# A change to a kernel

A Trainium2 kernel in raw Bass. Each change is traced through the code before it is run; then its result is given, and at the end why.

## The inputs

From the reference program:

~~~python
kernel_name = 'mk_prb_d1_jaxref_r8_b21353'
_drawn_inputs = setup_inputs
def setup_inputs(seed: int=0):
    np.random.seed(seed)
    _w = jnp.asarray
    def _L0_attn_setup():
        import jax, jax.numpy as jnp
        import numpy as np
        import math
        N_EMBED = 256
        N_HEAD = 16
        HEAD_DIM = N_EMBED // N_HEAD // 2
        LAYER = 2
        LAMBDA_INIT = 0.8 - 0.6 * math.exp(-0.3 * (LAYER - 1))
        B, T = (2, 256)
        EPS = 1e-05
        def _causal_sdpa(q, k, v):
            Tq = q.shape[2]
            scale = 1.0 / math.sqrt(q.shape[-1])
            scores = jnp.einsum('bhqd,bhkd->bhqk', q, k) * scale
            mask = jnp.tril(jnp.ones((Tq, Tq), dtype=bool))
            scores = jnp.where(mask, scores, -jnp.inf)
            probs = jax.nn.softmax(scores, axis=-1)
            return jnp.einsum('bhqk,bhkv->bhqv', probs, v)
        key = jax.random.key(seed)
        ks = jax.random.split(key, 7)
        s = 1.0 / math.sqrt(N_EMBED)
        return {'x': jax.random.normal(ks[0], (B, T, N_EMBED), dtype=jnp.float32), 'Wqkv': jax.random.normal(ks[1], (N_EMBED, 3 * N_EMBED), dtype=jnp.float32) * s, 'Wproj': jax.random.normal(ks[2], (N_EMBED, N_EMBED), dtype=jnp.float32) * s, 'lambda_q1': jax.random.normal(ks[3], (HEAD_DIM,), dtype=jnp.float32) * 0.1, 'lambda_k1': jax.random.normal(ks[4], (HEAD_DIM,), dtype=jnp.float32) * 0.1, 'lambda_q2': jax.random.normal(ks[5], (HEAD_DIM,), dtype=jnp.float32) * 0.1, 'lambda_k2': jax.random.normal(ks[6], (HEAD_DIM,), dtype=jnp.float32) * 0.1}
    _L0_attn_in = _L0_attn_setup()
    def _L0_ffn_setup():
        import jax, jax.numpy as jnp
        import numpy as np
        BF16 = jnp.bfloat16
        E4M3 = jnp.float8_e4m3fn
        FEATURES = 256
        HIDDEN = 1024
        B, S = (4, 256)
        def _qdot(x, w, out_dtype=BF16):
            return jnp.dot(x.astype(E4M3), w.astype(E4M3), preferred_element_type=out_dtype)
        key = jax.random.key(seed)
        k1, k2, k3 = jax.random.split(key, 3)
        x = jax.random.normal(k1, (B, S, FEATURES), dtype=BF16)
        w_gating = jax.random.normal(k2, (2, FEATURES, HIDDEN), dtype=jnp.float32) / np.sqrt(FEATURES)
        w_linear = jax.random.normal(k3, (HIDDEN, FEATURES), dtype=jnp.float32) / np.sqrt(HIDDEN)
        return {'x': x, 'w_gating': w_gating, 'w_linear': w_linear}
    _L0_ffn_in = _L0_ffn_setup()
    _d = {'L0_attn_x': _L0_attn_in['x'], 'L0_attn_Wqkv': _L0_attn_in['Wqkv'], 'L0_attn_Wproj': _L0_attn_in['Wproj'], 'L0_attn_lambda_q1': _L0_attn_in['lambda_q1'], 'L0_attn_lambda_k1': _L0_attn_in['lambda_k1'], 'L0_attn_lambda_q2': _L0_attn_in['lambda_q2'], 'L0_attn_lambda_k2': _L0_attn_in['lambda_k2'], 'L0_ffn_w_gating': _L0_ffn_in['w_gating'], 'L0_ffn_w_linear': _L0_ffn_in['w_linear']}
    _x0 = _d['L0_attn_x']
    _d['L0_attn_x'] = jax.random.normal(jax.random.fold_in(jax.random.key(seed), 1), (1, 1024, 256), dtype=_x0.dtype)
    del _x0
    return _d
def setup_inputs(seed=0):
    import zlib
    import numpy as np
    out = dict(_drawn_inputs(seed))
    spreads = {}
    factors = {'L0_attn_lambda_k1': 41.885, 'L0_attn_lambda_q2': 6.881, 'L0_attn_lambda_k2': 4.014}
    for name, (base, spread) in spreads.items():
        noise = np.random.default_rng([zlib.crc32(name.encode()), seed]).standard_normal(out[name].shape)
        drawn = base * np.exp(spread * noise) if base else spread * noise
        out[name] = jnp.asarray(drawn.astype(out[name].dtype))
    for name, factor in factors.items():
        out[name] = (out[name] * factor).astype(out[name].dtype)
    return out
~~~

## The kernel

This version passes the check below. Parts that the changes do not touch are left out, as marked.

~~~python
import math
from contextlib import ExitStack
import concourse.bass as bass
from concourse import mybir
ALU = mybir.AluOpType
ACT = mybir.ActivationFunctionType
AX_X = mybir.AxisListType.X
F32 = mybir.dt.float32
BF16 = mybir.dt.bfloat16
FP8 = mybir.dt.float8e4
I32 = mybir.dt.int32
P = 128
T = 1024
C = 256
TB = T // P
KC = C // P
HEADS = 16
DK = 8
DV = 16
HG = 4
J = 4
BR = 2
HID = 1024
HC = HID // P
HALF = 512
NPART = 3
ROWS = NPART * NPART * DK
ROWS_M = ROWS + NPART
VW = 32
UNIT = 3 * HALF
# ... lines 31 to 33 left out
SCALE = 1.0 / math.sqrt(DK)
NEG = -3.0e38
MARGIN = 1.02
SAFE = 40.0
PIECES = [
    [(0, 4, 0, 0), (3, 1, 384, 512), (1, 3, 128, 640), (0, 4, 512, 1024)],
    [(1, 4, 512, 0), (2, 4, 512, 512), (3, 4, 512, 1024)],
# ... lines 41 to 67 stand in the diff
    def __init__(self, eng, sem):
        self.eng, self.sem, self.base, self.n = eng, sem, 0, 0
    def mark(self, ins):
        ins.then_inc(self.sem, 1)
        self.n += 1
    def wait(self):
        self.eng.wait_ge(self.sem, self.base + self.n)
    def step(self, ins):
        self.mark(ins)
        self.wait()
# ... lines 78 to 83 left out
def diff_attention_ffn_kernel(nc, x, w_qkv, w_proj, lq1, lk1, lq2, lk2, w_gating, w_linear, out):
    x_rows = x[0].rearrange("(b p) c -> p b c", p=P)
    out_rows = out[0].rearrange("(b p) c -> p b c", p=P)
    with ExitStack() as ctx:
        def sb(name, shape, dt):
            return ctx.enter_context(nc.sbuf_tensor(name, shape, dt))
        def sem(name):
            return ctx.enter_context(nc.semaphore(name))
        ps = ctx.enter_context(nc.psum_tensor("ps", [P, 8, HALF], F32))
        probs = sb("probs", [P, STEPS, UNIT], F32)
        arena = probs[:, :, :].rearrange("p s u -> p (s u)")
        taken = [0]
        def early(words):
            at = taken[0]
# ... lines 98 to 100 left out
        w_gate = early(2 * KC * HID).rearrange("p (g k h) -> p g k h", g=2, k=KC)
        w_lin = early(HC * C).rearrange("p (c n) -> p c n", c=HC)
        parts = early(4 * NPART * T // 2).bitcast(BF16).rearrange("p (i a t) -> p i a t", i=4, a=NPART)
        max_rest = early(2 * T)[0:32, :].rearrange("p (a t) -> p a t", a=2)
        w_q = early(KC * 3 * C).rearrange("p (k n) -> p k n", k=KC)
        xn = early(TB * C).rearrange("p (b c) -> p b c", b=TB)
        hidden16 = arena[:, STEPS * UNIT - HC * T // 2:STEPS * UNIT].bitcast(BF16).rearrange(
            "p (c t) -> p c t", c=HC)
        hidden = sb("hidden", [P, HC, T], FP8)
        squares = sb("squares", [P, 4, T], BF16)
        x_sb = sb("x_sb", [P, TB, C], F32)
        xn_t = sb("xn_t", [P, KC, T], F32)
        x8 = sb("x8", [P, KC, T], FP8)
        w_gate8 = sb("w_gate8", [P, 2, KC, HID], FP8)
        w_lin8 = sb("w_lin8", [P, HC, C], FP8)
        w_p = sb("w_p", [P, 2, C], F32)
        lam_in = sb("lam_in", [P, 4, DK], F32)
        lam_w = sb("lam_w", [P, 16], F32)
        lam_junk = sb("lam_junk", [P, 2, DK], F32)
        neg_lam = sb("neg_lam", [P, 1], F32)
        stats = sb("stats", [P, TB, 6], F32)
        mean_var = sb("mean_var", [P, TB, 2], F32)
# ... lines 123 to 131 stand in the diff
        q_st = sb("q_st", [P, BR, J, T], BF16)
        k_st = sb("k_st", [P, BR, J, T], BF16)
        causal = sb("causal", [P, T], BF16)
        max_junk = sb("max_junk", [P, 2, T], BF16)
        picks = sb("picks", [P, BR, HG * BR * J], BF16)
        k_most = sb("k_most", [32, 4], F32)
        most = sb("most", [32, 2, 32], F32)
        flag = sb("flag", [1, 2], I32)
        max_now = sb("max_now", [P, BR, TB, J], F32)
        max_all = sb("max_all", [P, TB, HG * BR * J], F32)
        max_parts = sb("max_parts", [32, NPART, T], BF16)
# ... lines 143 to 145 left out
        diff_now = sb("diff_now", [P, 32, DV], F32)
        square = sb("square", [P, 32, DV], F32)
        ss_now = sb("ss_now", [P, 32], F32)
        newton = sb("newton", [P, 4, 32], F32)
        halved = sb("halved", [P, 32], I32)
# ... lines 151 to 160 stand in the diff
            "ident_set", "causal_set", "ones_set", "v_cleared", "v_ones"))
        dve_own, pool_own, act_own = sem("dve_own"), sem("pool_own"), sem("act_own")
        pool_went_on, dve_went_on = sem("pool_went_on"), sem("dve_went_on")
        dve_general = sem("dve_general")
        var_ready, root_ready, xn_ready, xt_ready, xt_out, x8_ready = (sem(n) for n in (
            "var_ready", "root_ready", "xn_ready", "xt_ready", "xt_out", "x8_ready"))
        qk_ready, hi_ready, rest_ready, mid_ready, low_ready = (sem(n) for n in (
            "qk_ready", "hi_ready", "rest_ready", "mid_ready", "low_ready"))
        v_ready, v_out = sem("v_ready"), sem("v_out")
        parts_written = [sem("parts_written0"), sem("parts_written1")]
        w8_ready, up_ready, gelu_ready, hidden_ready, down_ready, ffn_out, res_ready = (sem(n) for n in (
            "w8_ready", "up_ready", "gelu_ready", "hidden_ready", "down_ready", "ffn_out", "res_ready"))
        dots_ready, lam_exp, lam_ready = sem("dots_ready"), sem("lam_exp"), sem("lam_ready")
        st_in = [sem("stack0_in"), sem("stack1_in")]
        row_scores, row_taken, max_ready, max_t, m_written = (sem(n) for n in (
            "row_scores", "row_taken", "max_ready", "max_t", "m_written"))
        row_st_in = [sem("row_stack0_in"), sem("row_stack1_in")]
        again_in = [sem("again0_in"), sem("again1_in")]
        picks_set, squared, norms_ready, bound_ready, flag_ready, max_split, zeros_set = (sem(n) for n in (
            "picks_set", "squared", "norms_ready", "bound_ready", "flag_ready", "max_split", "zeros_set"))
        scores_ready, exp_done, masked = sem("scores_ready"), sem("exp_done"), sem("masked")
# ... lines 182 to 199 stand in the diff
            sp.dma_start(q_st[ROWS:ROWS_M, br, :, :],
                         m_dram[bass.ds(hg * (BR * J) + br * J, J)].rearrange("h a t -> a h t")
# ... lines 202 to 209 stand in the diff
                for k in range(KC):
                    sp.dma_start(w_gate[:, g, k, :], w_gating[g, k * P:(k + 1) * P, :]).then_inc(wg_in, 16)
            for n, v in enumerate((lq1, lk1, lq2, lk2)):
                sp.dma_start(lam_in[:, n, :], v.partition_broadcast(P)).then_inc(lam_in_s, 16)
            sp.dma_start(w_lin, w_linear.rearrange("(c p) n -> p c n", p=P)).then_inc(wl_in, 16)
            for j in range(J):
                for e in range(2):
# ... lines 217 to 233 stand in the diff
                for br in range(BR):
                    sp.wait_ge(st_in[br], 64)
                    sp.sem_inc(row_st_in[br], 64)
                with sp.Fori(1, HG) as i:
                    for br in range(BR):
                        sp.wait_ge(row_scores, i * (BR * J * TB) + (br - 1) * J * TB)
                        load_stack(sp, i, br, row_st_in, False)
                sp.wait_ge(row_scores, HG * BR * J * TB)
                for br in range(BR):
                    load_stack(sp, 0, br, again_in, False)
                for br in range(BR):
                    sp.wait_ge(again_in[br], 64)
                sp.wait_ge(max_split, 1)
            sp.dma_start(m_dram, max_parts[:, :, :]).then_inc(m_written, 16)
            sp.wait_ge(m_written, 16)
            for br in range(BR):
                load_m(sp, 0, br)
            with sp.Fori(1, HG) as i:
                for br in range(BR):
                    sp.wait_ge(scores_ready, i * (BR * STEPS) + (br - 1) * STEPS)
                    load_stack(sp, i, br, st_in, True)
            for b in range(TB // 2):
                sp.wait_ge(y_added, b + 1)
                sp.dma_start(out_rows[:, 2 * b:2 * b + 2, :], y[:, 2 * b:2 * b + 2, :]).then_inc(y_out, 16)
            sp.wait_ge(y_out, 64)
        @block.gpsimd
        def _(pool):
            own = Own(pool, pool_own)
            own.step(pool.memset(ident[:, :], 0.0))
            pool.affine_select(out=ident[:, :], in_=ident[:, :], pattern=[[-1, P]], compare_op=ALU.not_equal,
                               fill=1.0, base=0, channel_multiplier=1).then_inc(ident_set, 1)
            pool.wait_ge(ident_set, 1)
            pool.memset(k_st[64:96, :, :, :], 1.0).then_inc(ones_set, 1)
            pool.wait_ge(ones_set, 1)
            own.step(pool.memset(v_all[:, :, :, :], 0.0))
            pool.memset(v_all[:, :, :, :].rearrange("p g b (j w) -> p (g b j) w", j=J)[:, :, DV:DV + 1], 1.0
                        ).then_inc(v_ones, 1)
            own.step(pool.memset(picks[:, :, :], 0.0))
            for br in range(BR):
                v = picks[:, br, :].rearrange("p (g s j) -> p g s j", g=HG, s=BR)[:, :, br, :]
                own.step(pool.memset(v, 1.0))
                own.step(pool.affine_select(out=v, in_=v, pattern=[[-J * DK, HG], [-DK, J]], compare_op=ALU.is_ge,
                                            fill=0.0, base=0, channel_multiplier=1))
                pool.affine_select(out=v, in_=v, pattern=[[J * DK, HG], [DK, J]], compare_op=ALU.is_ge,
                                   fill=0.0, base=DK - 1, channel_multiplier=-1).then_inc(picks_set, 1)
                pool.wait_ge(picks_set, br + 1)
            own.step(pool.memset(causal[:, :], 0.0))
# ... lines 281 to 288 stand in the diff
            with pool.Fori(0, HG * BR) as g:
                for n in range(STEPS):
                    if not DIAGONALS[n // J]:
                        continue
                    pool.wait_ge(exp_done, g * STEPS + n + 1)
                    pool.sem_inc(pool_went_on, 1)
                    for at, stride, count in DIAGONALS[n // J]:
                        blocks, pattern = probs[:, n, at:at + P], [[1, P]]
                        if count > 1:
                            blocks = probs[:, n, at:at + stride * count].rearrange(
                                "p (k s) -> p k s", k=count)[:, :, 0:P]
                            pattern = [[0, count], [1, P]]
                        ins = pool.affine_select(out=blocks, in_=blocks, pattern=pattern, compare_op=ALU.is_ge,
                                                 fill=0.0, base=0, channel_multiplier=-1)
                    ins.then_inc(masked, 1)
            for h in range(2):
                pool.wait_ge(ffn_out, h + 1)
                pool.tensor_tensor(x_sb[:, 4 * h:4 * h + 4, :].rearrange("p b c -> p (b c)"),
# ... lines 307 to 330 stand in the diff
                if u > 0:
                    mid(act, u - 1)
            mid(act, 7)
            act.wait_ge(v_ones, 1)
            for b in range(TB):
                act.wait_ge(v_ready, b // 2 + 1)
# ... lines 337 to 354 stand in the diff
            with act.Fori(0, HG * BR) as g:
                for n in range(STEPS):
                    act.wait_ge(scores_ready, g * STEPS + n + 1)
                    if n == 9:
                        act.wait_ge(hidden_cast, HC)
                    act.activation(probs[:, n, :], ps[:, 3 * (n % 2):3 * (n % 2) + 3, :].rearrange(
# ... lines 361 to 365 left out
            for h in range(2):
                act.wait_ge(down_ready, h + 1)
                act.activation(ffn[:, h, :], ps[:, 2 * h:2 * h + 2, :].rearrange("p b n -> p (b n)"), ACT.Copy
                               ).then_inc(ffn_out, 1)
        def bound(dve, own):
            dve.wait_ge(norms_ready, 1)
            q2 = ps[0:32, 0:2, :].rearrange("p b n -> p (b n)")
            own.step(dve.tensor_reduce(k_most[:, 0:1], ps[0:32, 2:4, :].rearrange("p b n -> p (b n)"), AX_X, ALU.max))
            dve.wait_ge(zeros_set, 1)
            dve.tensor_scalar(max_parts[:, 0, :], q2, k_most[:, 0:1], -0.5 * MARGIN, ALU.add, ALU.mult
                              ).then_inc(bound_ready, 1)
            dve.wait_ge(bound_ready, 1)
            own.step(dve.tensor_reduce(most[:, 0, 0:1], max_parts[:, 0, :], AX_X, ALU.min))
            own.step(dve.transpose(most[:, 1, :], most[:, 0, :]))
            own.step(dve.tensor_reduce(k_most[0:1, 2:3], most[0:1, 1, :], AX_X, ALU.min))
            own.step(dve.tensor_scalar(k_most[0:1, 3:4], k_most[0:1, 2:3], -SAFE / SCALE, -1.0,
                                       ALU.is_ge, ALU.mult))
            dve.tensor_scalar(flag[0:1, 0:1], k_most[0:1, 3:4], 1.0, None, ALU.add).then_inc(flag_ready, 1)
        @block.vector
        def _(dve):
# ... lines 386 to 392 stand in the diff
                    own.mark(dve.bn_aggr(mean_var[:, b, :], stats[:, b, :]))
                own.wait()
                dve.tensor_scalar(rstd[:, 0, 4 * h:4 * h + 4], mean_var[:, 4 * h:4 * h + 4, 1], EPS, None, ALU.add
                                  ).then_inc(var_ready, 1)
            stats_of(0)
            for h in range(2):
                dve.wait_ge(root_ready, h + 1)
                own.step(dve.reciprocal(rstd[:, 2, 4 * h:4 * h + 4], rstd[:, 1, 4 * h:4 * h + 4]))
                for b in range(4 * h, 4 * h + 4):
                    dve.tensor_scalar(xn[:, b, :], x_sb[:, b, :], mean_var[:, b, 0:1], rstd[:, 2, b:b + 1],
                                      ALU.subtract, ALU.mult).then_inc(xn_ready, 1)
# ... lines 404 to 424 stand in the diff
                dve.tensor_tensor(rest[:, u % 2, :], ps[:, (4 + u) % 8, :],
                                  parts[:, i, 0, h * HALF:(h + 1) * HALF], ALU.subtract).then_inc(rest_ready, 1)
# ... lines 427 to 454 stand in the diff
            dve.wait_ge(hidden_ready, len(FFN))
            for c in range(HC):
                dve.tensor_copy(hidden[:, c, :], hidden16[:, c, :], saturate=False).then_inc(hidden_cast, 1)
            dve.wait_ge(flag_ready, 1)
            with dve.If(dve.value_load(flag[0:1, 0:1], min_val=0, max_val=1) == 1):
# ... lines 460 to 462 left out
                with dve.Fori(0, HG) as i:
                    for br in range(BR):
                        for j in range(J):
                            for b in range(TB):
                                w = (br * J + j) * TB + b
                                keys = P * (b + 1)
                                dve.wait_ge(row_scores, i * (BR * J * TB) + w + 1)
                                dve.wait_ge(row_taken, i * (BR * J * TB) + w + 1)
                                dve.sem_inc(dve_went_on, 1)
                                dve.tensor_tensor_reduce(
                                    out=max_junk[:, w % 2, 0:keys],
                                    in0=ps[:, 2 * (w % 2):2 * (w % 2) + 2, :].rearrange("p b n -> p (b n)")[:, 0:keys],
                                    in1=causal[:, T - keys:T], scale=1.0, scalar=NEG, op0=ALU.add, op1=ALU.max,
                                    accum_out=max_now[:, br, b, j:j + 1]).then_inc(row_taken, 1)
                        dve.wait_ge(row_taken, i * (BR * J * TB) + (br + 1) * J * TB + 2)
# ... lines 478 to 487 left out
            dve.wait_ge(v_out, TB)
            for h in range(2):
                dve.tensor_copy(v_now[:, 4 * h:4 * h + 4, :], v_all[:, 0, 4 * h:4 * h + 4, :]).then_inc(v_set[h], 1)
            for h in range(2):
                dve.sem_inc(o_taken[h], 1)
            def take(i, br, h, last):
                dve.wait_ge(o_ready[h], i * BR + br + 1)
                dve.transpose(o_t[:, br, 16 * h:16 * h + 16, :].rearrange("p b w -> p (b w)"), ps[:, 6 + h, :]
                              ).then_inc(o_taken[h], 1)
                if br == 1 and not last:
                    dve.tensor_copy(v_now[:, 4 * h:4 * h + 4, :],
                                    v_all[:, bass.ds(i + 1, 1), 4 * h:4 * h + 4, :]).then_inc(v_set[h], 1)
            def divide(i, br, h, b):
                dve.wait_ge(o_taken[h], i * BR + br + 2)
# ... lines 502 to 518 left out
            def finish(i):
                for br in range(BR):
                    take(i, br, 0, False)
                    take(i, br, 1, False)
                    dve.wait_ge(o_taken[0], i * BR + br + 2)
# ... lines 524 to 527 left out
                for _ in range(3):
                    own.step(dve.scalar_tensor_tensor(ms_sum, root, -0.5, root, ALU.mult, ALU.mult))
                    own.step(dve.tensor_tensor(u, ms_sum, ms, ALU.mult))
                    own.step(dve.scalar_tensor_tensor(root, u, 1.5, root, ALU.add, ALU.mult))
                own.step(scale_by_root(i, both))
            def finish_last(i):
                halves = [slice(0, 16), slice(16, 32)]
# ... lines 535 to 540 left out
                for h in range(2):
                    dve.wait_ge(rms_ready, h + 1)
                    own.step(dve.reciprocal(root[:, halves[h]], u[:, halves[h]]))
                    own.step(scale_by_root(i, halves[h]))
                    dve.transpose(out_t[:, 1, h * HALF:(h + 1) * HALF],
                                  fin[:, halves[h], 2:4, :].rearrange("p b g d -> p b (g d)")).then_inc(out_t_ready, 1)
            with dve.Fori(0, HG - 1) as i:
                own.enter(i, 4 + 4 + 2 + 9 + 1)
                finish(i)
                own.leave(HG - 1)
            dve.transpose(out_t[:, 0, :], fin[:, :, 0:2, :].rearrange("p b g d -> p b (g d)")).then_inc(out_t_ready, 1)
            finish_last(HG - 1)
            for b in range(TB // 2):
                dve.wait_ge(res_ready, b // 2 + 1)
                dve.wait_ge(y_ready, b + 1)
                dve.tensor_tensor(y[:, 2 * b:2 * b + 2, :].rearrange("p b c -> p (b c)"), ps[:, 4 + b, :],
                                  x_sb[:, 2 * b:2 * b + 2, :].rearrange("p b c -> p (b c)"), ALU.add
                                  ).then_inc(y_added, 1)
        @block.tensor
        def _(pe):
            pe.wait_ge(ident_set, 1)
            def transposes(h):
                for b in range(4 * h, 4 * h + 4):
                    pe.wait_ge(xn_ready, b + 1)
                    for k in range(KC):
                        ins = pe.transpose(ps[:, 2 * h + k, (b % 4) * P:(b % 4 + 1) * P],
                                           xn[:, b, k * P:(k + 1) * P], ident[:, :])
                ins.then_inc(xt_ready, 1)
# ... lines 569 to 579 stand in the diff
            for b in range(TB):
                pe.wait_ge(rest_ready, b // 2 + 1)
                for k in range(KC):
                    ins = pe.matmul(ps[:, 4 + b // 2, (b % 2) * C:(b % 2 + 1) * C],
                                    xn_t[:, k, b * P:(b + 1) * P], w_q[:, k, 2 * C:3 * C],
# ... lines 585 to 620 stand in the diff
                        for j in range(J):
                            for b in range(TB):
                                w = (br * J + j) * TB + b
                                pe.wait_ge(row_taken, i * (BR * J * TB) + w + 1)
                                for h in range(b // 4 + 1):
                                    n = min(HALF, P * (b + 1) - h * HALF)
                                    ins = pe.matmul(ps[:, 2 * (w % 2) + h, 0:n], q_st[0:ROWS, br, j, b * P:(b + 1) * P],
                                                    k_st[0:ROWS, br, j, h * HALF:h * HALF + n], start=True, stop=True)
                                ins.then_inc(row_scores, 1)
                pe.wait_ge(max_ready, HG * BR)
                for b in range(TB):
                    ins = pe.transpose(ps[0:32, 4 + b // 4, (b % 4) * P:(b % 4 + 1) * P], max_all[:, b, :], ident[:, :])
                ins.then_inc(max_t, 1)
            def scores(i, n):
                br, u, j = n // STEPS, n % STEPS // J, n % J
# ... lines 636 to 643 stand in the diff
                    bank = 3 * (n % 2) + at // HALF
                    ins = pe.matmul(ps[:, bank, at % HALF:at % HALF + wide * P],
                                    k_st[0:ROWS_M, br, j, kb * P:(kb + 1) * P],
                                    q_st[0:ROWS_M, br, j, q0:q0 + wide * P], start=True, stop=True)
# ... lines 648 to 689 stand in the diff
                        scores(i, n + LAG)
                    else:
                        scores(i + 1, n + LAG - BR * STEPS)
                    values(i, n)
            all_units = HG * BR * STEPS
            for n in range(BR * STEPS):
                if n + LAG < BR * STEPS:
                    scores(HG - 1, n + LAG)
                if n == BR * STEPS - 4:
                    pe.wait_ge(exp_done, all_units - 1)
                    pe.wait_ge(w8_ready, 5)
                    pe.wait_ge(hidden_cast, HC)
                    for b in range(DOWN_EARLY):
                        down(b)
                values(HG - 1, n)
            pe.wait_ge(exp_done, all_units)
# ... lines 706 to 713 stand in the diff
    import numpy as np
    import concourse.bacc as bacc
    from concourse.bass_utils import run_bass_kernel_spmd
    nc = bacc.Bacc("TRN2", target_bir_lowering=False, num_devices=1)
    arrays, args = {}, []
    for name in _INS:
        a = np.ascontiguousarray(inputs[name])
        arrays[name] = a
        args.append(nc.dram_tensor(name, a.shape, mybir.dt.from_np(a.dtype), kind="ExternalInput").ap())
    out = nc.dram_tensor("out", (1, T, C), F32, kind="ExternalOutput").ap()
# ... lines 724 to 726 left out
~~~

## The check

Each version is built for the chip and then run in the instruction-level simulator with its race detector on. The run must end, and the outputs must be finite and agree with the reference within bounds. A version can fail by a data race, a semaphore race, a deadlock, NaN or inf, wrong values, a read of memory that it has not written, or a refusal by the build. The simulator fills memory that was never written with NaN and refuses most reads of bytes that still belong to an earlier tile.

## Change 1, to the kernel above

~~~diff
--- before.py
+++ after.py
@@ -41,27 +41,14 @@
     [(2, 2, 256, 0), (6, 2, 768, 256), (7, 1, 896, 512), (5, 3, 640, 640), (4, 4, 512, 1024)],
 ]
 DIAGONALS = [[(0, 512, 2), (640, 0, 1)], [], [(0, 256, 3), (640, 384, 2)]]
-VALUE_ORDER = [[0, 3, 2, 1], [0, 1, 2], [0, 4, 3, 2, 1]]
 STEPS = 12
-def value_steps():
-    steps = []
-    for u, order in enumerate(VALUE_ORDER):
-        blocks = [(u, PIECES[u][p][0], 1, PIECES[u][p][2] + P * w, PIECES[u][p][3] + P * w, u == 0 and p in (0, 3) and w == 0)
-                  for p in order for w in range(PIECES[u][p][1])]
-        for at in range(0, len(blocks), 3):
-            merged = []
-            for b in blocks[at:at + 3]:
-                if merged and merged[-1][1] == b[1] and merged[-1][4] + P * merged[-1][2] == b[4] \
-                        and merged[-1][3] // HALF == b[3] // HALF:
-                    merged[-1] = (*merged[-1][:2], merged[-1][2] + 1, *merged[-1][3:])
-                else:
-                    merged.append(b)
-            steps.append(merged)
-    return steps
-VALUE_STEPS = value_steps()
+VALUE_STEPS = [(0, 0), (0, 3), (0, 2), (0, 1), (1, 0), (1, 1), (1, 2), (2, 4), (2, 0), (2, 3), (2, 1), (2, 2)]
+OPENS = (0, 1)
 CLOSES = (8, 11)
+SECOND_KEYS = 7
+QK_UNITS = [(0, 0), (1, 0), (2, 0), (0, 1), (1, 1), (3, 0), (2, 1), (3, 1)]
 FFN = [(h, c) for h in range(2) for c in range(HC)]
-PAIR = [2, 3, 2, 3] + [0, 1, 2, 3] * 3
+PAIR = [2, 3, 0, 1, 2, 3, 0, 1, 2, 0, 1, 3, 0, 1, 2, 3]
 RING = 4
 DOWN_EARLY = 3
 class Own:
@@ -123,9 +110,8 @@
         rstd = sb("rstd", [P, 3, TB], F32)
         ident = sb("ident", [P, P], F32)
         rest = sb("rest", [P, 2, HALF], F32)
-        ring = w_gate.rearrange("p g k h -> p (g k h)").bitcast(BF16)[:, 0:3 * RING * HALF].rearrange(
-            "p (w r n) -> p w r n", w=3, r=RING)
-        gate16, gated, up16 = (ring[:, n] for n in range(3))
+        gated = w_gate.rearrange("p g k h -> p (g k h)").bitcast(BF16)[:, 0:RING * HALF].rearrange(
+            "p (r n) -> p r n", r=RING)
         ffn = rest[:, :, :].bitcast(BF16)
         v_all = sb("v_all", [P, HG, TB, J * VW], F32)
         v_now = sb("v_now", [P, TB, J * VW], F32)
@@ -151,10 +137,10 @@
         fin = xn_t[:, :, :].rearrange("p k t -> p (k t)").rearrange("p (b g d) -> p b g d", b=32, g=HG)
         out_t = squares[:, :, :].rearrange("p i t -> p (i t)").bitcast(F32).rearrange("p (h t) -> p h t", h=2)
         y = arena[:, 4 * T:6 * T].rearrange("p (b c) -> p b c", b=TB)
-        q_dram = nc.dram_tensor("q_parts", [BR, HEADS, NPART, DK, T], BF16, kind="Internal").ap()
-        k_dram = nc.dram_tensor("k_parts", [BR, HEADS, NPART, NPART, DK, T], BF16, kind="Internal").ap()
+        q_dram = nc.dram_tensor("q_parts", [BR, NPART, DK, HEADS, T], BF16, kind="Internal").ap()
+        k_dram = nc.dram_tensor("k_parts", [BR, NPART, DK, HEADS, T], BF16, kind="Internal").ap()
         m_dram = nc.dram_tensor("m_parts", [HG * BR * J, NPART, T], BF16, kind="Internal").ap()
-        x_in = [sem(f"x_in{b}") for b in range(TB)]
+        x_in = [sem(f"x_in{b}") for b in range(TB // 2)]
         wq_in, wg_in, wl_in, wp_in, lam_in_s = (sem(n) for n in (
             "wq_in", "wg_in", "wl_in", "wp_in", "lam_in_s"))
         ident_set, causal_set, ones_set, v_cleared, v_ones = (sem(n) for n in (
@@ -182,18 +168,19 @@
         o_ready = [sem("o_ready0"), sem("o_ready1")]
         o_taken = [sem("o_taken0"), sem("o_taken1")]
         v_set = [sem("v_set0"), sem("v_set1")]
-        gate_out, up_out, hidden_cast, norms_used = (sem(n) for n in ("gate_out", "up_out", "hidden_cast", "norms_used"))
+        hidden_cast = sem("hidden_cast")
         ms_ready, rms_ready, out_t_ready, y_ready, y_added, y_out = (sem(n) for n in (
             "ms_ready", "rms_ready", "out_t_ready", "y_ready", "y_added", "y_out"))
         block = ctx.enter_context(nc.Block())
-        TENSORS = [("q", 0), ("k", 0), ("q", 1), ("k", 1)]
         def load_stack(sp, hg, br, arrived, with_max):
             heads = bass.ds(hg * J, J)
+            q = q_dram[br, :, :, heads].rearrange("a d h t -> (a d) (h t)")
+            sp.dma_start(q_st[0:ROWS, br, :, :],
+                         q.unsqueeze(0).broadcast_to([NPART, NPART * DK, J * T])).then_inc(arrived[br], 16)
             for b in range(NPART):
-                sp.dma_start(q_st[24 * b:24 * b + 24, br, :, :],
-                             q_dram[br, heads].rearrange("h a d t -> (a d) h t")).then_inc(arrived[br], 16)
-            sp.dma_start(k_st[0:ROWS, br, :, :],
-                         k_dram[br, heads].rearrange("h b a d t -> (b a d) h t")).then_inc(arrived[br], 16)
+                k = k_dram[br, b, :, heads].rearrange("d h t -> d (h t)")
+                sp.dma_start(k_st[24 * b:24 * b + 24, br, :, :],
+                             k.unsqueeze(0).broadcast_to([NPART, DK, J * T])).then_inc(arrived[br], 16)
             if with_max:
                 load_m(sp, hg, br)
         def load_m(sp, hg, br):
@@ -202,8 +189,8 @@
                          ).then_inc(st_in[br], 16)
         @block.sync
         def _(sp):
-            for b in range(TB // 2):
-                sp.dma_start(x_sb[:, b, :], x_rows[:, b, :]).then_inc(x_in[b], 16)
+            for b in (0, 4):
+                sp.dma_start(x_sb[:, b:b + 2, :], x_rows[:, b:b + 2, :]).then_inc(x_in[b // 2], 16)
             for k in range(KC):
                 sp.dma_start(w_q[:, k, :], w_qkv[k * P:(k + 1) * P, :]).then_inc(wq_in, 16)
             for g in range(2):
@@ -217,17 +204,15 @@
                     sp.dma_start(w_p[32 * j + 16 * e:32 * j + 16 * e + 16, :, :],
                                  w_proj.rearrange("(p e j d) n -> e j d p n", p=2, e=2, j=J)[e, j]
                                  ).then_inc(wp_in, 16)
-            for i, (kind, br) in enumerate(TENSORS):
-                sp.wait_ge(low_ready, 4 + i + 1)
-                for a in range(NPART):
-                    if kind == "q":
-                        sp.dma_start(q_dram[br, :, a], parts[:, i, a, :]).then_inc(parts_written[br], 16)
-                    else:
-                        for r in range(NPART):
-                            sp.dma_start(k_dram[br, :, a, r], parts[:, i, a, :]).then_inc(parts_written[br], 16)
             sp.wait_ge(ones_set, 1)
             for br in range(BR):
-                sp.wait_ge(parts_written[br], 16 * (NPART + NPART * NPART))
+                for i in (2 * br, 2 * br + 1):
+                    sp.wait_ge(low_ready, QK_UNITS.index((i, 1)) + 1)
+                    to = (q_dram, k_dram)[i % 2]
+                    for a in range(NPART):
+                        sp.dma_start(to[br, a].rearrange("d h t -> h d t"), parts[:, i, a, :]
+                                     ).then_inc(parts_written[br], 16)
+                sp.wait_ge(parts_written[br], 16 * 2 * NPART)
                 load_stack(sp, 0, br, st_in, False)
             sp.wait_ge(flag_ready, 1)
             with sp.If(sp.value_load(flag[0:1, 0:1], min_val=0, max_val=1) == 1):
@@ -281,8 +266,11 @@
             pool.affine_select(out=causal[:, T - P:T], in_=causal[:, T - P:T], pattern=[[-1, P]],
                                compare_op=ALU.is_ge, fill=NEG, base=0, channel_multiplier=1
                                ).then_inc(causal_set, 1)
+            own.step(pool.memset(most[:, :, :], 0.0))
+            pool.memset(max_parts[:, :, :], 0.0).then_inc(zeros_set, 1)
             for u in range(8):
-                i, cols = u % 4, slice(u // 4 * HALF, (u // 4 + 1) * HALF)
+                i, h = QK_UNITS[u]
+                cols = slice(h * HALF, (h + 1) * HALF)
                 pool.wait_ge(hi_ready, u + 1)
                 pool.tensor_tensor(squares[:, i, cols], parts[:, i, 0, cols], parts[:, i, 0, cols], ALU.mult
                                    ).then_inc(squared, 1)
@@ -307,24 +295,24 @@
                                    x_sb[:, 4 * h:4 * h + 4, :].rearrange("p b c -> p (b c)"),
                                    ffn[:, h, :], ALU.add).then_inc(res_ready, 1)
         def mid(act, u):
-            i, h = u % 4, u // 4
+            i, h = QK_UNITS[u]
             act.wait_ge(rest_ready, u + 1)
             act.activation(parts[:, i, 1, h * HALF:(h + 1) * HALF], rest[:, u % 2, :], ACT.Copy
                            ).then_inc(mid_ready, 1)
         @block.scalar
         def _(act):
             own = Own(act, act_own)
-            for b in range(TB // 2, TB):
-                act.dma_start(x_sb[:, b, :], x_rows[:, b, :]).then_inc(x_in[b], 16)
+            for b in (2, 6):
+                act.dma_start(x_sb[:, b:b + 2, :], x_rows[:, b:b + 2, :]).then_inc(x_in[b // 2], 16)
             for h in range(2):
                 act.wait_ge(var_ready, h + 1)
                 act.activation(rstd[:, 1, 4 * h:4 * h + 4], rstd[:, 0, 4 * h:4 * h + 4], ACT.Sqrt).then_inc(root_ready, 1)
-            for h in range(2):
                 act.wait_ge(xt_ready, h + 1)
-                act.activation(xn_t[:, :, h * HALF:(h + 1) * HALF], ps[:, 2 * h:2 * h + 2, :], ACT.Copy
-                               ).then_inc(xt_out, 1)
+                for k in range(KC):
+                    act.activation(xn_t[:, k, h * HALF:(h + 1) * HALF], ps[:, 2 * h + k, :], ACT.Copy
+                                   ).then_inc(xt_out, 1)
             for u in range(8):
-                i, h = u % 4, u // 4
+                i, h = QK_UNITS[u]
                 cols = slice(h * HALF, (h + 1) * HALF)
                 act.wait_ge(qk_ready, u + 1)
                 act.activation(parts[:, i, 0, cols], ps[:, (4 + u) % 8, :], ACT.Copy).then_inc(hi_ready, 1)
@@ -337,18 +325,12 @@
                 act.activation(v_all[:, :, b, :].rearrange("p g (j w) -> p g j w", j=J)[:, :, :, 0:DV],
                                ps[:, 4 + b // 2, (b % 2) * C:(b % 2 + 1) * C].rearrange(
                                    "p (g j d) -> p g j d", g=HG, j=J), ACT.Copy).then_inc(v_out, 1)
-            for s in range(len(FFN) + 1):
-                if s < len(FFN):
-                    act.wait_ge(up_ready, s + 1)
-                    if s >= RING:
-                        act.wait_ge(gelu_ready, s - RING + 1)
-                    act.activation(gate16[:, s % RING, :], ps[:, 2 * PAIR[s], :], ACT.Copy).then_inc(gate_out, 1)
-                if s > 0:
-                    act.wait_ge(gate_out, s)
-                    if s > RING:
-                        act.wait_ge(hidden_ready, s - RING)
-                    act.activation(gated[:, (s - 1) % RING, :], gate16[:, (s - 1) % RING, :], ACT.Gelu_apprx_tanh
-                                   ).then_inc(gelu_ready, 1)
+            for n in range(len(FFN)):
+                act.wait_ge(up_ready, n + 1)
+                if n >= RING:
+                    act.wait_ge(hidden_ready, n - RING + 1)
+                act.activation(gated[:, n % RING, :], ps[:, 2 * PAIR[n], :], ACT.Gelu_apprx_tanh
+                               ).then_inc(gelu_ready, 1)
             act.wait_ge(dots_ready, 2)
             act.activation(lam_w[:, 2:4], lam_w[:, 0:2], ACT.Exp).then_inc(lam_exp, 1)
             act.wait_ge(hidden_ready, len(FFN))
@@ -386,7 +368,7 @@
             own = Own(dve, dve_own)
             def stats_of(h):
                 for b in range(4 * h, 4 * h + 4):
-                    dve.wait_ge(x_in[b], 16)
+                    dve.wait_ge(x_in[b // 2], 16)
                     own.mark(dve.bn_stats(stats[:, b, :], x_sb[:, b, :]))
                 own.wait()
                 for b in range(4 * h, 4 * h + 4):
@@ -404,21 +386,17 @@
                 if h == 0:
                     stats_of(1)
             for h in range(2):
-                dve.wait_ge(xt_out, h + 1)
+                dve.wait_ge(xt_out, (h + 1) * KC)
                 dve.tensor_copy(x8[:, :, h * HALF:(h + 1) * HALF], xn_t[:, :, h * HALF:(h + 1) * HALF],
                                 saturate=False).then_inc(x8_ready, 1)
-            dve.wait_ge(wg_in, 64)
-            for g in range(2):
-                for k in range(KC):
-                    dve.tensor_copy(w_gate8[:, g, k, :], w_gate[:, g, k, :], saturate=False).then_inc(w8_ready, 1)
             def low(u):
-                i, h = u % 4, u // 4
+                i, h = QK_UNITS[u]
                 dve.wait_ge(mid_ready, u + 1)
                 cols = slice(h * HALF, (h + 1) * HALF)
                 dve.tensor_tensor(parts[:, i, 2, cols], rest[:, u % 2, :], parts[:, i, 1, cols], ALU.subtract
                                   ).then_inc(low_ready, 1)
             for u in range(8):
-                i, h = u % 4, u // 4
+                i, h = QK_UNITS[u]
                 if u >= 2:
                     dve.wait_ge(low_ready, u - 1)
                 dve.wait_ge(hi_ready, u + 1)
@@ -427,28 +405,22 @@
                 if u > 0:
                     low(u - 1)
             low(7)
-            dve.wait_ge(wl_in, 16)
-            dve.tensor_copy(w_lin8[:, :, :], w_lin, saturate=False).then_inc(w8_ready, 1)
+            dve.wait_ge(wg_in, 64)
+            for g in range(2):
+                for k in range(KC):
+                    dve.tensor_copy(w_gate8[:, g, k, :], w_gate[:, g, k, :], saturate=False).then_inc(w8_ready, 1)
             dve.wait_ge(lam_in_s, 64)
             for n in range(2):
                 dve.tensor_tensor_reduce(out=lam_junk[:, n, :], in0=lam_in[:, 2 * n, :], in1=lam_in[:, 2 * n + 1, :],
                                          scale=1.0, scalar=0.0, op0=ALU.mult, op1=ALU.add,
                                          accum_out=lam_w[:, n:n + 1]).then_inc(dots_ready, 1)
-            dve.memset(max_parts[:, :, :], 0.0).then_inc(zeros_set, 1)
-            own.step(dve.memset(most[:, :, :], 0.0))
             bound(dve, own)
-            for s in range(len(FFN) + 1):
-                if s < len(FFN):
-                    dve.wait_ge(up_ready, s + 1)
-                    if s >= RING:
-                        dve.wait_ge(hidden_ready, s - RING + 1)
-                    dve.tensor_copy(up16[:, s % RING, :], ps[:, 2 * PAIR[s] + 1, :]).then_inc(up_out, 1)
-                if s > 0:
-                    h, c = FFN[s - 1]
-                    dve.wait_ge(up_out, s)
-                    dve.wait_ge(gelu_ready, s)
-                    dve.tensor_tensor(hidden16[:, c, h * HALF:(h + 1) * HALF], up16[:, (s - 1) % RING, :],
-                                      gated[:, (s - 1) % RING, :], ALU.mult).then_inc(hidden_ready, 1)
+            dve.wait_ge(wl_in, 16)
+            dve.tensor_copy(w_lin8[:, :, :], w_lin, saturate=False).then_inc(w8_ready, 1)
+            for n, (h, c) in enumerate(FFN):
+                dve.wait_ge(gelu_ready, n + 1)
+                dve.tensor_tensor(hidden16[:, c, h * HALF:(h + 1) * HALF], ps[:, 2 * PAIR[n] + 1, :],
+                                  gated[:, n % RING, :], ALU.mult).then_inc(hidden_ready, 1)
             dve.wait_ge(lam_exp, 1)
             own.step(dve.tensor_tensor(lam_w[:, 4:5], lam_w[:, 3:4], lam_w[:, 2:3], ALU.subtract))
             own.step(dve.tensor_scalar(neg_lam[:, :], lam_w[:, 4:5], -LAMBDA_INIT, None, ALU.add))
@@ -569,11 +541,11 @@
             transposes(0)
             pe.wait_ge(wq_in, 32)
             for u in range(8):
-                i, h = u % 4, u // 4
+                i, h = QK_UNITS[u]
                 if u == 1:
                     transposes(1)
-                pe.wait_ge(xt_out, h + 1)
                 for k in range(KC):
+                    pe.wait_ge(xt_out, h * KC + k + 1)
                     ins = pe.matmul(ps[:, (4 + u) % 8, :], w_q[:, k, i * P:(i + 1) * P],
                                     xn_t[:, k, h * HALF:(h + 1) * HALF], start=(k == 0), stop=(k == KC - 1))
                 ins.then_inc(qk_ready, 1)
@@ -585,36 +557,34 @@
                                     start=(k == 0), stop=(k == KC - 1))
                 if b % 2 == 1:
                     ins.then_inc(v_ready, 1)
-            pe.wait_ge(rest_ready, 8)
-            pe.wait_ge(picks_set, BR)
-            pe.wait_ge(squared, 8)
-            for t in range(2):
-                for half in range(2):
-                    for br in range(BR):
-                        ins = pe.matmul(ps[0:32, 2 * t + half, :], picks[:, br, :],
-                                        squares[:, 2 * br + t, half * HALF:(half + 1) * HALF],
-                                        start=(br == 0), stop=(br == BR - 1))
-            ins.then_inc(norms_ready, 1)
+                if b == 5:
+                    pe.wait_ge(rest_ready, 8)
+                    pe.wait_ge(picks_set, BR)
+                    pe.wait_ge(squared, 8)
+                    for t in range(2):
+                        for half in range(2):
+                            for br in range(BR):
+                                ins = pe.matmul(ps[0:32, 2 * t + half, :], picks[:, br, :],
+                                                squares[:, 2 * br + t, half * HALF:(half + 1) * HALF],
+                                                start=(br == 0), stop=(br == BR - 1))
+                    ins.then_inc(norms_ready, 1)
             pe.wait_ge(x8_ready, 2)
             pe.wait_ge(w8_ready, 4)
-            for s, (h, c) in enumerate(FFN):
-                if s == 0:
-                    pe.wait_ge(v_out, TB)
-                if s == 4:
+            for n, (h, c) in enumerate(FFN):
+                if n < 2:
+                    pe.wait_ge(v_out, TB // 2 * (n + 1))
+                elif n < 4:
                     pe.wait_ge(bound_ready, 1)
-                if s in (2, 3) or s >= 6:
-                    before = s - 2 if s < 4 else s - 4
-                    pe.wait_ge(gate_out, before + 1)
-                    pe.wait_ge(up_out, before + 1)
+                else:
+                    pe.wait_ge(hidden_ready, max(m for m in range(n) if PAIR[m] == PAIR[n]) + 1)
                 for g in range(2):
                     for k in range(KC):
-                        ins = pe.matmul(ps[:, 2 * PAIR[s] + g, :], w_gate8[:, g, k, c * P:(c + 1) * P],
+                        ins = pe.matmul(ps[:, 2 * PAIR[n] + g, :], w_gate8[:, g, k, c * P:(c + 1) * P],
                                         x8[:, k, h * HALF:(h + 1) * HALF], start=(k == 0), stop=(k == KC - 1))
                 ins.then_inc(up_ready, 1)
             pe.wait_ge(flag_ready, 1)
             with pe.If(pe.value_load(flag[0:1, 0:1], min_val=0, max_val=1) == 1):
-                pe.wait_ge(gate_out, len(FFN))
-                pe.wait_ge(up_out, len(FFN))
+                pe.wait_ge(hidden_ready, len(FFN))
                 with pe.Fori(0, HG) as i:
                     for br in range(BR):
                         pe.wait_ge(row_st_in[br], i * 64 + 64)
@@ -636,8 +606,7 @@
                 if n % STEPS == 0:
                     pe.wait_ge(st_in[br], i * 80 + 80)
                 if isinstance(i, int) and i == 0 and n < 2:
-                    pe.wait_ge(gate_out, len(FFN) - 2 + n)
-                    pe.wait_ge(up_out, len(FFN) - 2 + n)
+                    pe.wait_ge(hidden_ready, len(FFN) - 2 + n)
                 else:
                     pe.wait_ge(exp_done, i * (BR * STEPS) + n - 1)
                 for kb, wide, q0, at in PIECES[u]:
@@ -648,42 +617,38 @@
                 ins.then_inc(scores_ready, 1)
             def values(i, n):
                 br, m = n // STEPS, n % STEPS
-                u = m // 4
+                u, p = VALUE_STEPS[m]
+                kb, wide, q0, at = PIECES[u][p]
+                half = q0 // HALF
                 if u == 1:
                     pe.wait_ge(exp_done, i * (BR * STEPS) + br * STEPS + 2 * J)
                 else:
                     pe.wait_ge(masked, i * (BR * 2 * J) + br * 2 * J + (J if u == 0 else 2 * J))
                 if m < 2:
                     pe.wait_ge(o_taken[m], i * BR + br + 1)
-                if br == 0 and m in (0, 8):
-                    pe.wait_ge(v_set[m // 8], i + 1)
-                for k, (_, kb, wide, q0, at, opens) in enumerate(VALUE_STEPS[m]):
-                    half = q0 // HALF
-                    closes = (m == CLOSES[0] and k == 0) or (m == CLOSES[1] and k == len(VALUE_STEPS[m]) - 1)
-                    for j in range(J):
-                        ins = pe.matmul(ps[32 * j:32 * j + 32, 6 + half, q0 % HALF:q0 % HALF + wide * P],
-                                        v_now[:, kb, 32 * j:32 * j + 32], probs[:, u * J + j, at:at + wide * P],
-                                        start=opens, stop=closes, skip_group_check=True)
-                    if closes:
-                        ins.then_inc(o_ready[half], 1)
+                if br == 0 and m in (0, SECOND_KEYS):
+                    pe.wait_ge(v_set[m // SECOND_KEYS], i + 1)
+                for j in range(J):
+                    ins = pe.matmul(ps[32 * j:32 * j + 32, 6 + half, q0 % HALF:q0 % HALF + wide * P],
+                                    v_now[:, kb, 32 * j:32 * j + 32], probs[:, u * J + j, at:at + wide * P],
+                                    start=(m in OPENS), stop=(m in CLOSES), skip_group_check=True)
+                if m in CLOSES:
+                    ins.then_inc(o_ready[half], 1)
             def down(b):
                 for c in range(HC):
                     ins = pe.matmul(ps[:, b // 2, (b % 2) * C:(b % 2 + 1) * C], hidden[:, c, b * P:(b + 1) * P],
                                     w_lin8[:, c, :], start=(c == 0), stop=(c == HC - 1))
                 if b % 4 == 3:
                     ins.then_inc(down_ready, 1)
-            def project(h):
-                pe.wait_ge(out_t_ready, h + 2)
+            def project(h, p):
                 for b in range(4 * h, 4 * h + 4):
-                    for p in range(2):
-                        ins = pe.matmul(ps[:, 4 + b // 2, (b % 2) * C:(b % 2 + 1) * C], out_t[:, p, b * P:(b + 1) * P],
-                                        w_p[:, p, :], start=(p == 0), stop=(p == 1))
-                    if b % 2 == 1:
+                    ins = pe.matmul(ps[:, 4 + b // 2, (b % 2) * C:(b % 2 + 1) * C], out_t[:, p, b * P:(b + 1) * P],
+                                    w_p[:, p, :], start=(p == 0 and b % 2 == 0), stop=(p == 1), skip_group_check=True)
+                    if p == 1 and b % 2 == 1:
                         ins.then_inc(y_ready, 1)
             for n in range(LAG):
                 scores(0, n)
-            pe.wait_ge(gate_out, len(FFN))
-            pe.wait_ge(up_out, len(FFN))
+            pe.wait_ge(hidden_ready, len(FFN))
             with pe.Fori(0, HG - 1) as i:
                 for n in range(BR * STEPS):
                     if n + LAG < BR * STEPS:
@@ -706,8 +671,14 @@
             for b in range(DOWN_EARLY, TB):
                 down(b)
             pe.wait_ge(wp_in, 16 * 8)
-            for h in range(2):
-                project(h)
+            pe.wait_ge(out_t_ready, 1)
+            project(0, 0)
+            for h in range(2):
+                pe.wait_ge(o_taken[h], HG * BR + 1)
+            project(1, 0)
+            for h in range(2):
+                pe.wait_ge(out_t_ready, h + 2)
+                project(h, 1)
 _INS = ["L0_attn_x", "L0_attn_Wqkv", "L0_attn_Wproj", "L0_attn_lambda_q1", "L0_attn_lambda_k1",
         "L0_attn_lambda_q2", "L0_attn_lambda_k2", "L0_ffn_w_gating", "L0_ffn_w_linear"]
 def kernel(**inputs):
~~~

### Trace

1. Hunks in order.
- Constants: `VALUE_STEPS` becomes 12 (u, p) pairs; `OPENS`, `SECOND_KEYS`, `QK_UNITS` and a new `PAIR` appear.
- `gated` alone is carved from `w_gate`; `gate16` and `up16` go.
- `q_dram`/`k_dram` are relaid as [BR, NPART, DK, HEADS, T]; `x_in` has 4 semaphores; `gate_out`, `up_out`, `norms_used` go.
- `load_stack` reads through broadcasts; the DMA queues load x in pairs of blocks.
- SP writes parts per `br`.
- Pool takes the memsets of `most` and `max_parts`.
- Scalar: sqrt and `xn_t` copies interleave, `xt_out` counts per k, Gelu reads PSUM.
- Vector: gate casts move after `low`, the `w_lin8` cast after `bound`; the product reads PSUM.
- PE: unit order, norms inside the V loop, FFN waits, `values`, `project`.

2. x loads. SP loads b=0,4 into `x_in[0]`, `x_in[2]`; Activation loads b=2,6 into `x_in[1]`, `x_in[3]`. `dve.wait_ge(x_in[b // 2], 16)` sees one DMA per semaphore, full count 16. Covered.

3. Can the interleaved Activation start-up deadlock? At h=0 Activation waits `var_ready` 1, then `xt_ready` 1. Vector computes four `xn` blocks after `root_ready` 1, and PE `transposes(0)` needs only `xn_ready` 4. Vector then runs `stats_of(1)`, raising `var_ready` to 2. PE unit 0 needs `xt_out` 1 and 2, which come from h=0; `transposes(1)` follows. Unit 3, (0,1), needs 3 and 4. The chain advances.

4. Banks at unit 4: (4+4)%8=0 was a transpose bank. PE had already waited `xt_out` 4 at unit 3, and all four copies out of banks 0–3 are complete by then. Units 4–7 are clear to write. `x8` waits `(h+1)*KC`, that is 2 and 4.

5. `QK_UNITS` contains each (i,h) once, and `hi_ready`, `rest_ready`, `mid_ready`, `low_ready` and the squares all use the same u. SP waits `low_ready` 4 for i=0, 5 for i=1, 7 for i=2, 8 for i=3. Is the h=0 half of each done by then? Their positions are 0, 1, 2 and 5, all earlier, incremented by one in-order engine. Yes.

6. DRAM layout. A write puts parts[h*8+d, t] at [br, a, d, h, t]. The q read merges (a d) at stride HEADS*T and (h t) contiguous, 24 rows of 4096, repeated 3 times: row 24b+8a+d is q part a. The k read for b gives rows 24b+8r+d = k part b. The old stacks had exactly these rows. Counts: 1+3 DMAs give 64, `load_m` makes 80; 6 writes per br give 96. SP waits 96 before reading, the completion wait the Trainium skill requires between dependent DMAs.

7. Is the load's shape legal? The source is [3,24,4096] and the destination [72,4,1024], both 294912 elements. The destination keeps partitions on dim 0 as written. The passing writes already pair `parts[:, i, a, :]` [128,T] with a [16,8,T] view, so unequal ranks with equal counts are accepted on this path. A repeated source is allowed. Some doubt about the builder's splitting remains.

8. Memsets on Pool. `own.step(pool.memset(most...))` completes before the `max_parts` memset, which increments `zeros_set`. `bound` waits `zeros_set` before writing `max_parts`, and writes `most` after that. Both initialisations precede the first use.

9. Norms after b=5 use banks 0–3, formerly units 4–7; `rest_ready` 8 shows they are read. `squared` 8 depends on `hi_ready` only, so Pool does not wait for V. V's b=6,7 continue in bank 7 and `v_ready` 4 follows. `v_ready` is attached before `ins` is reused.

10. FFN. n=0 uses banks 4,5, holding V b=0..3: `v_out` 4. n=1 uses 6,7: `v_out` 8. n=2,3 use 0–3 after `bound_ready`, when both norm reads are done. n=4 (pair 2) waits `hidden_ready` 1; n=8 waits 5; n=9 (pair 0, last 6) waits 7; n=11 (pair 3, last 5) waits 6; n=15 (last 11) waits 12. The product is the last reader of a pair, after Gelu, so both banks are free. Gelu n=4 waits `hidden_ready` 1 before reusing slot 0. Vector reads only one PSUM tensor there.

11. `gated` takes 4 KiB of the 16 KiB `w_gate`. It is first written after `up_ready`, which follows `w8_ready` 4, and Vector's first four increments are the gate casts. `w_lin8` is the fifth, before any `hidden_ready`, hence before exp overwrites `w_lin`. `hidden16` overlays `w_q` and `xn` (words 14336 up), whose PE reads precede `up_ready`.

12. First scores. Step 0 uses banks 0–2: pairs 0 and 1 end at n=12 and 13, wait 14. Step 1 uses 3–5: pair 2 ends at 14, wait 15. Values wait 16 for banks 6,7. The margins are exact. Do br=1 parts survive exp? Scores need `st_in` 80, including `load_m`, which SP issues after `parts_written[1]` 96.

13. Values. m=0 is piece (0,4,0,0), columns 0–511 of bank 6; m=1 is (0,4,512,1024), all of bank 7. Each start therefore covers its bank per quadrant. Half 0 then gets m=2,3 and m=8, (2,2,256,0), its last; half 1 ends at m=11. Keys ≥4 first occur at m=7, where `v_set[1]` is awaited. After m=8 the keys are 5, 6, 7, so refilling `v_now[:, 0:4]` on `o_ready[0]` is safe.

14. Unit 2 now begins at m=7 and needs score 11 issued, so `LAG` must be at least 4, where the old order needed 3. `LAG`'s line is left out, so this cannot be settled. Overwrite safety on the upper side stays at 8 for slots 0 and 8, and slot 4 relaxes.

15. `project`. Even b starts and clears the bank's bits; odd b at p=0 finds them clear and overwrites, the idiom the Trainium skill gives for groups sharing a bank. p=1 adds. Banks 4,5 follow `exp_done` all; banks 6,7 follow `o_taken` 9 = 1+8. `out_t_ready` 1, then 2 and 3, come in Vector order. `y_ready` rises only at p=1, in b order.

16. Precision: gate and up lose their bf16 rounding before Gelu and product. This flips a few fp8 roundings in hidden, averaged over 1024 terms beside the residual; probably small. Removed semaphore names do not appear in any printed remaining line.

17. No certain fault was found. The riskiest new accesses are scores 0 and 1 on FFN banks, closed by `pe.wait_ge(hidden_ready, len(FFN) - 2 + n)`. What remains is the unseen `LAG` (deadlock), the builder's splitting in step 7 and the rounding change. A pass is forecast.

Verdict before the run: it passes the check (chance of passing: 77 in 100).

### Result

The version passed the check.

## Why change 1 passed

A near version failed with a data race:

~~~text
PsumBankConflict: PSUM bank conflict (core 0): DVE READ(ps) and the earlier PE WRITE(ps) both use PSUM bank 4, partitions 0-31, and nothing orders them: the earlier instruction is PE instruction #962 and engine DVE is only synchronized with PE instructions through #961.
Prior Instruction I-2512 :  PE Matmult out=[dt.float32@ps_set+2304:[[4096, 128], [1, 256]]] in=[dt.float32@w_p_set+256:[[512, 128], [1, 256]], dt.float32@squares_set+1152:[[2048, 128], [1, 128]]] start_tensor_calc=False stop_tensor_calc=True tile_size=(128, 128) tile_position=(0, 0)  update:S[y_ready]++1
[cut]
~~~

From that version to this one:

~~~diff
--- before.py
+++ after.py
@@ -239,5 +239,5 @@
                     load_stack(sp, i, br, st_in, True)
             for b in range(TB // 2):
-                sp.wait_ge(y_added, 2 * b + 2)
+                sp.wait_ge(y_added, b + 1)
                 sp.dma_start(out_rows[:, 2 * b:2 * b + 2, :], y[:, 2 * b:2 * b + 2, :]).then_inc(y_out, 16)
             sp.wait_ge(y_out, 64)
@@ -523,8 +523,9 @@
             dve.transpose(out_t[:, 0, :], fin[:, :, 0:2, :].rearrange("p b g d -> p b (g d)")).then_inc(out_t_ready, 1)
             finish_last(HG - 1)
-            for b in range(TB):
-                dve.wait_ge(res_ready, b // 4 + 1)
+            for b in range(TB // 2):
+                dve.wait_ge(res_ready, b // 2 + 1)
                 dve.wait_ge(y_ready, b + 1)
-                dve.tensor_tensor(y[:, b, :], ps[:, 4 + b // 2, (b % 2) * C:(b % 2 + 1) * C], x_sb[:, b, :], ALU.add
+                dve.tensor_tensor(y[:, 2 * b:2 * b + 2, :].rearrange("p b c -> p (b c)"), ps[:, 4 + b, :],
+                                  x_sb[:, 2 * b:2 * b + 2, :].rearrange("p b c -> p (b c)"), ALU.add
                                   ).then_inc(y_added, 1)
         @block.tensor
@@ -644,5 +645,5 @@
                     ins = pe.matmul(ps[:, 4 + b // 2, (b % 2) * C:(b % 2 + 1) * C], out_t[:, p, b * P:(b + 1) * P],
                                     w_p[:, p, :], start=(p == 0 and b % 2 == 0), stop=(p == 1), skip_group_check=True)
-                    if p == 1:
+                    if p == 1 and b % 2 == 1:
                         ins.then_inc(y_ready, 1)
             for n in range(LAG):
~~~

The place nearest to breaking is the final projection. Two blocks share each bank: `ps[:, 4 + b // 2, (b % 2) * C:(b % 2 + 1) * C]`. Bank 4 holds b=0 and b=1.

This version raises `y_ready` only under `if p == 1 and b % 2 == 1`. DVE waits `y_ready` b+1 and reads the whole bank `ps[:, 4 + b, :]`, so both second-half matmuls of that bank have completed. Later matmuls go to other banks.

The near version raised `y_ready` after every p=1 block and added one block at a time. The message's PE write is at `ps_set+2304`: 2304 = 4·512 + 256, so bank 4, columns 256–511. Its operands are `w_p_set+256` and `squares_set+1152` (1024 + 128), which is p=1, b=1. DVE was synchronised only through #961, likely b=0. The DVE instruction is cut; it is likely the b=0 add, reading columns 0–255 while #962 writes.

The deciding rule is that PE and DVE must not use one bank and quadrant unordered, even at disjoint columns. The message enforces it, and the Trainium skill's PSUM page states it for the chip. The kernel before the change had the same per-bank increment.

The trace in hindsight. The forecast was right. Step 15 decided it, but only in part: "`y_ready` rises only at p=1, in b order" is true, yet it leaves out `b % 2 == 1` and does not pair the count with DVE's full-bank read. Step 17 named the first scores as the riskiest access, and the near version broke elsewhere.



The result settles three doubts for the simulator: step 7's broadcast load builds, step 14's left-out `LAG` is sufficient, and step 16's rounding estimate, a guess, stays within the bounds. Step 11's offsets also rest on the left-out end of `early`.

To carry over. When two PE blocks share a PSUM bank and quadrant and a semaphore releases it to VectorE, check that the count is reached only after the last write to that bank and quadrant, not just to the columns being read, unless PE waits for VectorE's read before the later write.
